# A change to a kernel

A Trainium2 kernel in Tile for eight cores. Each change is traced through the code before it is run; then its result is given, and at the end why.

## The inputs

From the reference program:

~~~python
kernel_name = 'mk_decoder_postln_d1_seqx_r4_54f300'
~~~

The reference program's inputs, by name, type and shape, before any split over the cores:

~~~text
x: bfloat16 [1, 2048, 256]
ctx_1024: bfloat16 [1, 1601, 256]
L0_attn_wq: bfloat16 [256, 256]
L0_attn_bq: bfloat16 [256]
L0_attn_wk: bfloat16 [256, 256]
L0_attn_bk: bfloat16 [256]
L0_attn_wv: bfloat16 [256, 256]
L0_attn_bv: bfloat16 [256]
L0_attn_wo: bfloat16 [256, 256]
L0_attn_bo: bfloat16 [256]
L0_xattn_learnable_matrix: bfloat16 [256, 256]
L0_ffn_shared_w1: bfloat16 [1024, 256]
L0_ffn_shared_w2: bfloat16 [256, 1024]
L0_ffn_experts_w1: bfloat16 [8, 1024, 256]
L0_ffn_experts_w2: bfloat16 [8, 256, 1024]
L0_ffn_gate_w: bfloat16 [8, 256]
~~~

## The kernel

This version passes the check below.

~~~python
from contextlib import ExitStack
import numpy as np
from concourse import mybir, bass
import ml_dtypes
BF = mybir.dt.bfloat16
F32 = mybir.dt.float32
AF = mybir.ActivationFunctionType
OP = mybir.AluOpType
PSUM = bass.MemoryType.PSUM
NKB = 16
LATE = 4
LO, HI = 1e-30, 1e34
UNITS = [[k] for k in range(8)] + [[8, 9], [10, 11, 12], [13, 14, 15]]
def input_shard_spec():
    return {}
def _mask_table():
    k = np.arange(128)[None, :, None]
    i = np.arange(16)[None, None, :]
    r = np.arange(8)[:, None, None]
    m = (k <= 8 * i + r).astype(np.float32)
    m = np.tile(m[:, :, None, :], (1, 1, 4, 1)).reshape(8, 128, 64)
    return m.astype(ml_dtypes.bfloat16)
def _limit_table():
    p = np.arange(128)[None, :, None]
    t = np.arange(2)[None, None, :]
    r = np.arange(8)[:, None, None]
    return (8 * (128 * t + p) + r).astype(np.float32)
def _const_table():
    par = (np.arange(128) % 32) // 16
    pm = np.stack([(par == 0) * 0.25, (par == 1) * 0.25], 1)
    cb = np.eye(256) - 1.0 / 256.0
    cb = cb.reshape(2, 128, 256).transpose(1, 0, 2).reshape(128, 512)
    rsc = np.where(np.arange(128) < 72, 1.0, 0.125)[:, None]
    m = np.concatenate([np.eye(128), cb, pm, rsc], 1)
    return m.astype(ml_dtypes.bfloat16)
def kernel(tc, ins, outs):
    nc = tc.nc
    V, A, PE, G, SP = nc.vector, nc.scalar, nc.tensor, nc.gpsimd, nc.sync
    ET = mybir.EngineType
    x = ins["x"]
    ctx = ins["ctx_1024"]
    masks_d = nc.inline_tensor(_mask_table(), name="masks_d")
    limit_d = nc.inline_tensor(_limit_table(), name="limit_d")
    const_d = nc.inline_tensor(_const_table(), name="const_d")
    def softmax_true_max(tc, sbt, KT, Qp, Vg, oT, ident, lim, kidx, every):
        with tc.tile_pool(name="fb", bufs=1) as fb, tc.tile_pool(name="fbs", bufs=1) as fs, \
                tc.tile_pool(name="psF", bufs=1, space=PSUM) as psF:
            on = fb.tile([128, 4, 2, 2, 2, 32], BF, name="on")
            oc = fb.tile([128, 4, 32], BF, name="oc")
            of = on[:].rearrange("p s h e t d -> p (s h e t d)")
            Qf = Qp[:].rearrange("p h e q -> p (h e q)")
            Kf = KT[:].rearrange("p h r k -> p (h r k)")
            Vf = Vg[:].rearrange("p r j (n h) -> p (r j) n h", h=16)
            G.iota(kidx[:], [[1, 2048]], base=0, channel_multiplier=0, allow_small_or_imprecise_dtypes=True)
            sm = every[:].rearrange("p t r d -> p (t r d)").bitcast(F32)
            V.memset(on[:], 0.0)
            q4, pq, ps = [hq.tile([128, 8, 256], BF, name="hT")[:].rearrange("p a b -> p (a b)") for _ in range(3)]
            q4 = q4[0:32, :].rearrange("p (s k) -> p s k", s=4)
            ps = ps[:, 0:1024].rearrange("p (k q) -> p k q", k=8)
            with tc.For_i(0, 2, head_align_engines=[]) as h:
                k4 = fs.tile([32, 4, 2048], BF, name="ks")
                for s in range(4):
                    A.dma_start(out=k4[:, s, :], in_=Kf[32 * s:32 * s + 32, bass.ds(h * 2048, 2048)])
                    A.dma_start(out=q4[:, s, :], in_=Qf[32 * s:32 * s + 32, bass.ds(h * 512, 512)])
                ks = k4[:].rearrange("p s k -> p (s k)")
                qs = q4.rearrange("p s k -> p (s k)")
                with tc.For_i(0, 4, head_align_engines=[]) as s, tc.For_i(0, 2, head_align_engines=[]) as e,                         tc.For_i(0, 2, head_align_engines=[]) as t:
                    sc = psF.tile([128, 2048], F32, name="sc")
                    for ch in range(4):
                        PE.matmul(sc[:, ch * 512:(ch + 1) * 512], qs[:, bass.ds(s * 512 + e * 256 + t * 128, 128)],
                                  ks[:, bass.ds(s * 2048 + ch * 512, 512)], start=True, stop=True)
                    V.tensor_scalar(sm, kidx[:], lim[:, bass.ds(t, 1)], -1e30, OP.is_gt, OP.mult)
                    V.tensor_tensor(sm, sm, sc[:], OP.add)
                    nm = fs.tile([128, 1], F32, name="nm")
                    V.reduce_max(nm[:], sm, axis=mybir.AxisListType.X)
                    V.tensor_scalar(nm[:], nm[:], -1.0, None, OP.mult)
                    A.activation(pq, sm, AF.Exp, bias=nm[:])
                    pa = fs.tile([128, 32], F32, name="pa")
                    V.memset(pa[:], 0.0)
                    with tc.For_i(0, 2, head_align_engines=[]) as g:
                        tq = psF.tile([128, 8, 128], BF, name="tq")
                        for kb in range(8):
                            PE.transpose(tq[:, kb, :], pq[:, bass.ds(g * 1024 + kb * 128, 128)], ident)
                        V.tensor_copy(ps[:], tq[:])
                        pv = psF.tile([128, 32], F32, name="pv")
                        for kb in range(8):
                            PE.matmul(pv[:].unsqueeze(2), ps[:, kb, :], Vf[:, bass.ds(g * 8 + kb, 1), :, bass.ds(h * 8 + s * 2 + e, 1)].rearrange("p k n h -> p (k n) h"), start=(kb == 0), stop=(kb == 7))
                        V.tensor_tensor(pa[:], pa[:], pv[:], OP.add)
                    rc = fs.tile([128, 1], F32, name="rc")
                    V.reciprocal(rc[:], pa[:, 16:17])
                    V.tensor_scalar(of[:, bass.ds(s * 256 + h * 128 + e * 64 + t * 32, 16)], pa[:, 0:16], rc[:], None, OP.mult)
            for t in range(2):
                to = psF.tile([128, 8, 128], BF, name="tq")
                for h in range(2):
                    for b in range(2):
                        for c in range(4):
                            V.tensor_copy(oc[:, c, :], on[:, 2 * b + c // 2, h, c % 2, t, :])
                        PE.transpose(to[:, 2 * h + b, :], oc[:].rearrange("p c d -> p (c d)"), ident)
                V.tensor_copy(oT[:, :, t * 128:(t + 1) * 128], to[:, 0:4, :])
    with ExitStack() as es:
        cp = es.enter_context(tc.tile_pool(name="const", bufs=1))
        wp = es.enter_context(tc.tile_pool(name="wts", bufs=1))
        sb = es.enter_context(tc.tile_pool(name="sb", bufs=1))
        xk = sb.tile([128, 2, 256], BF, name="xk")
        xl = sb.tile([128, 2, 256], BF, name="xl")
        xkT = sb.tile([128, 2, 256], BF, name="xkT")
        xlT = sb.tile([128, 2, 256], BF, name="xlT")
        Tn = sb.tile([128, 2, 256], BF, name="Tn")
        TT = sb.tile([128, 2, 2, 128], BF, name="TT")
        W1T = wp.tile([128, 2, 9, 1024], BF, name="W1T")
        W2T = wp.tile([128, 8, 9, 256], BF, name="W2T")
        mask = cp.tile([128, 64], BF, name="mask")
        cst = cp.tile([128, 643], BF, name="cst")
        ident = cst[:, 0:128]
        Cb = cst[:, 128:640].rearrange("p (c d) -> p c d", c=2)
        pm = cst[:, 640:642]
        rsc = cst[:, 642:643]
        wq = cp.tile([128, 2, 256], BF, name="wq")
        wk = cp.tile([128, 2, 256], BF, name="wk")
        wv = cp.tile([128, 2, 256], BF, name="wv")
        Lm = cp.tile([128, 2, 256], BF, name="Lm")
        bq = cp.tile([128, 2], BF, name="bq")
        bk = cp.tile([128, 2], BF, name="bk")
        bvb = cp.tile([128, 256], BF, name="bvb")
        bo = cp.tile([1, 256], BF, name="bo")
        gwT = cp.tile([128, 2, 8], BF, name="gwT")
        WoP = cp.tile([128, 4, 256], BF, name="WoP")
        avg = cp.tile([128, 128], BF, name="avg")
        WoPc = cp.tile([128, 4, 256], BF, name="WoPc")
        boc = cp.tile([1, 256], BF, name="boc")
        cs = cp.tile([128, 8], F32, name="cs")
        ones1 = cp.tile([1, 256], BF, name="ones1")
        nhalf = cp.tile([128, 2], F32, name="nhalf")
        Kl = sb.tile([128, 2, 256], BF, name="Kl")
        Vl = sb.tile([128, 2, 256], BF, name="Vl")
        Mp = sb.tile([128, 2, 256], BF, name="Mp")
        KT = sb.tile([128, 2, 8, 256], BF, name="KT")
        Vg = sb.tile([128, 8, 2, 512], BF, name="Vg")
        Mg = sb.tile([128, 8, 2, 256], BF, name="Mg")
        onr = sb.tile([128, 2, 16, 32], BF, name="onr")
        A.preload_act_table_set("gelu_and_others")
        pid = SP.partition_id()
        SP.dma_start(out=xk[:], in_=x[0, bass.ds(pid * 256, 256), :].rearrange("(t p) d -> p t d", p=128))
        xv = x[0].rearrange("(t p e) d -> e p t d", t=2, e=8)
        SP.dma_start(out=xl[:], in_=xv[bass.ds(pid, 1)].rearrange("e p t d -> (e p) t d"))
        SP.dma_start(out=Tn[:, 0, :], in_=ctx[0, bass.ds(pid * 200, 128), :])
        SP.dma_start(out=Tn[0:72, 1, :], in_=ctx[0, bass.ds(pid * 200 + 128, 72), :])
        SP.dma_start(out=Tn[72:73, 1, :], in_=ctx[0, 1600:1601, :])
        def wload(t, n):
            A.dma_start(out=t[:], in_=ins[n].rearrange("(c p) d -> p c d", p=128))
        def bload(t, n):
            G.dma_start(out=t[:], in_=ins[n].rearrange("(c p) -> p c", p=128))
        A.dma_start(out=cst[:], in_=const_d[:, :])
        wload(wk, "L0_attn_wk")
        bload(bk, "L0_attn_bk")
        wload(Lm, "L0_xattn_learnable_matrix")
        wload(wv, "L0_attn_wv")
        wload(wq, "L0_attn_wq")
        bload(bq, "L0_attn_bq")
        G.dma_start(out=bvb[:], in_=ins["L0_attn_bv"][:].partition_broadcast(128))
        wrm = cp.tile([128, 128], BF, name="wrm")
        V.memset(wrm[:], 0.5)
        onebits = float(np.array([0x3F803F80], np.uint32).view(np.float32)[0])
        Vo = Vg[:].rearrange("p r j d -> p (r j) d").bitcast(F32)
        V.memset(Vo[:, 0:8, 128:256], onebits)
        G.memset(Vo[:, 8:16, 128:256], onebits)
        lim = cp.tile([128, 2], F32, name="lim")
        kidx = cp.tile([128, 2048], F32, name="kidx")
        dum = cp.tile([128, 1], BF, name="dum")
        okm = cp.tile([128, 2, 16], BF, name="okm")
        ones_c = cp.tile([128, 1], BF, name="ones_c")
        flag = cp.tile([1, 1], mybir.dt.int32, name="flag")
        SP.dma_start(out=mask[:], in_=masks_d[bass.ds(pid, 1)].rearrange("e p f -> p (e f)"))
        V.memset(WoP[:], 0.0)
        V.memset(onr[:], 0.0)
        wo_v = ins["L0_attn_wo"].rearrange("(t c d) n -> c d t n", c=4, d=16)
        for c in range(4):
            SP.dma_start(out=WoP[32 * c:32 * c + 16, :, :], in_=wo_v[c])
        SP.dma_start(out=lim[:], in_=limit_d[bass.ds(pid, 1)].rearrange("e p f -> p (e f)"))
        SP.dma_start(out=bo[:], in_=ins["L0_attn_bo"].rearrange("(a d) -> a d", a=1))
        for c in range(2):
            SP.dma_start(out=gwT[:, c, :], in_=ins["L0_ffn_gate_w"][:, c * 128:(c + 1) * 128].rearrange("e p -> p e"))
        V.memset(ones1[:], 1.0)
        V.memset(nhalf[:], -0.5)
        V.memset(avg[:], 1.0 / 256.0)
        V.memset(ones_c[:], 1.0)
        g32 = sb.tile([128, 2, 256], F32, name="g32")
        gs = sb.tile([128, 2], F32, name="gs")
        rscf = sb.tile([128, 1], F32, name="rscf")
        V.tensor_copy(rscf[:], rsc)
        tact = sb.tile([128, 2, 256], BF, name="tact")
        Mb = cp.tile([128, 2, 256], BF, name="Mb")
        every = sb.tile([128, 2, 8, 256], BF, name="every")
        Qp = sb.tile([128, 2, 2, 256], BF, name="Qp")
        oT = sb.tile([128, 4, 256], BF, name="oT")
        hq = es.enter_context(tc.tile_pool(name="hq", bufs=6))
        sp = es.enter_context(tc.tile_pool(name="st2", bufs=2))
        psM = es.enter_context(tc.tile_pool(name="psM", bufs=1, space=PSUM))
        def pr_pre(pr, c):
            cc = slice(c * 128, (c + 1) * 128)
            o = pr[c][:, 0:256]
            for k in range(2):
                PE.matmul(o, Cb[:, k, cc], xlT[:, k, :], start=(k == 0), stop=False, skip_group_check=True)
            PE.matmul(o, boc[:, cc], ones1[:], start=False, stop=False, skip_group_check=True)
            for j in range(2):
                PE.matmul(o, WoPc[:, j, cc], oT[:, j, :], start=False, stop=False, skip_group_check=True)
        with tc.tile_pool(name="pts", bufs=6) as pts, \
                tc.tile_pool(name="psS", bufs=3, space=PSUM) as psS, \
                tc.tile_pool(name="psO", bufs=1, space=PSUM) as psO, \
                tc.manual_schedule(engines={ET.PE, ET.Activation, ET.DVE}):
            def qproj(h):
                q = psS.tile([128, 2, 512], F32, name="st")
                for c in range(2):
                    PE.matmul(q[:, 0, 0:256], wq[:, c, h * 128:(h + 1) * 128], xlT[:, c, :], start=(c == 0), stop=(c == 1))
                for e in range(2):
                    V.tensor_scalar(Qp[:, h, e, :], q[:, 0, 0:256], bq[:, h:h + 1], pm[:, e:e + 1], OP.add, OP.mult)
            def kproj(h):
                t = psS.tile([128, 2, 512], F32, name="st")
                for c in range(2):
                    PE.matmul(t[:, 0, 0:256], wk[:, c, h * 128:(h + 1) * 128], xkT[:, c, :], start=(c == 0), stop=(c == 1))
                V.tensor_scalar(Kl[:, h, :], t[:, 0, 0:256], bk[:, h:h + 1], None, OP.add)
            def vproj():
                t = psM.tile([128, 512], F32, name="pm")
                for j in range(2):
                    for c in range(2):
                        PE.matmul(t[:, j * 256:(j + 1) * 256], xkT[:, c, j * 128:(j + 1) * 128], wv[:, c, :], start=(c == 0), stop=(c == 1))
                for j in range(2):
                    V.tensor_tensor(Vl[:, j, :].rearrange("p (d h) -> p h d", h=16), t[:, j * 256:(j + 1) * 256].rearrange("p (h d) -> p h d", h=16),
                                    bvb[:].rearrange("p (h d) -> p h d", h=16), OP.add)
            n = (128, 73)
            def ttr():
                t = psS.tile([128, 2, 512], F32, name="st")
                t = t[:].bitcast(BF)
                for j in range(2):
                    for c in range(2):
                        PE.transpose(t[:, j, c * 128:c * 128 + n[j]], Tn[0:n[j], j, c * 128:(c + 1) * 128], ident[0:n[j], 0:n[j]])
                for j in range(2):
                    A.copy(TT[:, :, j, 0:n[j]], t[:, j, 0:256].rearrange("p (c k) -> p c k", c=2)[:, :, 0:n[j]])
            def tgelu():
                t = psS.tile([128, 2, 512], F32, name="st")
                for j in range(2):
                    for c in range(2):
                        PE.matmul(t[0:n[j], j, 0:256], TT[:, c, j, 0:n[j]], Lm[:, c, :], start=(c == 0), stop=(c == 1))
                for j in range(2):
                    A.activation(g32[0:n[j], j, :], t[0:n[j], j, 0:256], AF.Gelu, accum_out=gs[0:n[j], j:j + 1])
                A.preload_act_table_set("exp_and_others")
            def mpre():
                V.tensor_scalar(gs[:, 0:1], gs[:, 0:1], -1.0 / 256.0, None, OP.mult)
                V.tensor_scalar(gs[0:73, 1:2], gs[0:73, 1:2], -1.0 / 256.0, None, OP.mult)
                V.tensor_scalar(tact[:, 0, :], g32[:, 0, :], gs[:, 0:1], None, OP.add)
                V.tensor_scalar(tact[0:73, 1, :], g32[0:73, 1, :], gs[0:73, 1:2], rscf[0:73, :], OP.add, OP.mult)
            def mpart():
                t = psM.tile([128, 512], F32, name="pm")
                for c in range(2):
                    PE.matmul(t[:, c * 256:(c + 1) * 256], tact[:, 0, c * 128:(c + 1) * 128], Tn[:, 0, :], start=True, stop=False)
                    PE.matmul(t[:, c * 256:(c + 1) * 256], tact[0:73, 1, c * 128:(c + 1) * 128], Tn[0:73, 1, :], start=False, stop=True)
                V.tensor_copy(Mp[:], t[:].rearrange("p (c d) -> p c d", c=2))
            def msum(g):
                if g == 0:
                    mt.append(psM.tile([128, 512], F32, name="pm"))
                t = mt[0]
                PE.matmul(t[:], ident, Mg[:, g, :, :], start=(g == 0), stop=(g == 7))
                if g < 7:
                    return
                for c in range(2):
                    V.reduce_sum(cs[:, c:c + 1], t[:, c * 256:(c + 1) * 256], axis=mybir.AxisListType.X)
                V.tensor_scalar(cs[:, 0:2], cs[:, 0:2], -1.0 / 256.0, None, OP.mult)
                for c in range(2):
                    V.tensor_scalar(Mb[:, c, :], t[:, c * 256:(c + 1) * 256], cs[:, c:c + 1], None, OP.add)
            def center(j):
                w, o, nr = (WoP[:, j, :], WoPc[:, j, :], 128) if j < 4 else (bo[:], boc[:], 1)
                k = cs[0:nr, 2 + j:3 + j]
                V.reduce_sum(k, w, axis=mybir.AxisListType.X)
                V.tensor_scalar(k, k, -1.0 / 256.0, None, OP.mult)
                V.tensor_scalar(o, w, k, None, OP.add)
            steps = [(h, kbs) for h in range(2) for kbs in UNITS]
            NS = len(steps)
            fill = {i: [] for i in range(NS + 2)}
            def add(i, f, *a):
                fill[i].append((f, a))
            mt, prs = [], []
            for g, i in enumerate((8, 9, 11, 12, 13, 14, 15, 16)):
                add(i, msum, g)
            for j in range(5):
                add(2 + j, center, j)
            sts, pend, po = {}, {}, {}
            def S(i):
                h, kbs = steps[i]
                sts[i] = [psS.tile([128, 2, 512], F32, name="st") for _ in range(2)]
                off = 0
                for kb in kbs:
                    nq = 256 - 16 * kb
                    for s in range(4):
                        PE.matmul(sts[i][s // 2][:, s % 2, off:off + 2 * nq], KT[32 * s:32 * s + 32, h, kb // 2, (kb % 2) * 128:(kb % 2 + 1) * 128],
                                  Qp[32 * s:32 * s + 32, h, :, 16 * kb:256], start=True, stop=True, tile_position=(32 * s, 0))
                    off += 2 * nq
            def EX(i):
                h, kbs = steps[i]
                w = sum(2 * (256 - 16 * kb) for kb in kbs)
                pend[i] = []
                for p in range(2):
                    pt = pts.tile([128, 2, 512], BF, name="pt")
                    A.activation(pt[:, :, 0:w], sts[i][p][:, :, 0:w], AF.Exp)
                    o2 = 0
                    for kb in kbs:
                        nq = 256 - 16 * kb
                        v = pt[:, :, o2:o2 + 2 * nq].rearrange("p b (e q) -> p b e q", e=2)[:, :, :, 0:16]
                        V.tensor_tensor(v, v, mask[:].rearrange("p (b e q) -> p b e q", b=2, e=2), OP.mult)
                        o2 += 2 * nq
                    pend[i].append(pt)
            def PV(i):
                h, kbs = steps[i]
                if h not in po:
                    po[h] = psO.tile([128, 512], F32, name="po")
                for p in range(2):
                    pt = pend[i][p]
                    off = 0
                    for kb in kbs:
                        nq = 256 - 16 * kb
                        for c in range(4):
                            b, e = c // 2, c % 2
                            PE.matmul(po[h][32 * c:32 * c + 32, p * 256 + 16 * kb:(p + 1) * 256], Vh[:, kb, 8 * h + 4 * p + c::16],
                                      pt[:, b, off + e * nq:off + (e + 1) * nq], start=(kb == 0 and p == 0), stop=(kb == 15 and p == 1),
                                      tile_position=(0, 32 * c), skip_group_check=True)
                        off += 2 * nq
            def norm(h):
                tr = sb.tile([128, 16, 32], F32, name="tr")
                rl = sb.tile([128, 16], F32, name="rl")
                lc = sb.tile([128, 16], F32, name="lc")
                V.transpose(tr[:], po[h][:])
                V.tensor_scalar(lc[:], tr[:, :, 16], LO, HI, OP.max, OP.min)
                V.tensor_tensor(okm[:, h, :], lc[:], tr[:, :, 16], OP.is_equal)
                V.reciprocal(rl[:], tr[:, :, 16])
                V.tensor_tensor(onr[:, h, :, 0:16], tr[:, :, 0:16], rl[:].unsqueeze(2).to_broadcast([128, 16, 16]), OP.mult)
                if h == 0:
                    V.transpose(oT[:, 0:2, :], onr[:, 0, :, :])
            Vh = Vg[:].rearrange("p r j d -> p (r j) d")
            def xpose(dst, src, ev):
                t = psS.tile([128, 2, 512], F32, name="st")
                tb = t[:].bitcast(BF)[:, 0, 0:512].rearrange("p (c k) -> p c k", c=2)
                for k in range(2):
                    for c in range(2):
                        PE.transpose(tb[:, c, k * 128:(k + 1) * 128], src[:, k, c * 128:(c + 1) * 128], ident)
                ev(dst[:], tb)
            warm = psS.tile([128, 2, 512], F32, name="st")
            for _ in range(44):
                PE.matmul(warm[:, 0, 0:96], wrm[:], wrm[:, 0:96], start=True, stop=True)
            xpose(xkT, xk, V.tensor_copy)
            ttr()
            kproj(0)
            xpose(xlT, xl, A.copy)
            tgelu()
            qproj(0)
            vproj()
            kproj(1)
            qproj(1)
            with tc.collective(replica_groups=[list(range(8))], shared_outs=[KT[:], Vg[:], Mg[:]], sems=4) as cc:
                def send(i, dst, src, pat):
                    return cc.remote_dma_broadcast_einops(dst, src, remote_sem=cc.sems[i], repeat=pat)
                i0 = send(0, KT[:, 0], Kl[:, 0], "R p d -> S p R d")
                i1 = send(1, Vg[:, :, :, 0:256], Vl[:], "R p j d -> S p R j d")
                i2 = send(2, KT[:, 1], Kl[:, 1], "R p d -> S p R d")
                cc.wait_inc(cc.sems[0], i0, acquire=[KT[:, 0]])
                cc.wait_inc(cc.sems[1], i1, acquire=[Vg[:]])
                cc.wait_inc(cc.sems[2], i2, acquire=[KT[:, 1]])
                S(0)
                mpre()
                EX(0)
                S(1)
                mpart()
                i3 = send(3, Mg[:].rearrange("p r c d -> p r (c d)"), Mp[:].rearrange("p c d -> p (c d)"), "R p d -> S p R d")
                cc.wait_inc(cc.sems[3], i3, acquire=[Mg[:]])
            for e in range(9):
                s1 = ins["L0_ffn_shared_w1"][:, :] if e == 0 else ins["L0_ffn_experts_w1"][e - 1]
                s2 = ins["L0_ffn_shared_w2"][:, :] if e == 0 else ins["L0_ffn_experts_w2"][e - 1]
                SP.dma_start_transpose(out=W1T[:, :, e, :], in_=s1)
                SP.dma_start_transpose(out=W2T[:, :, e, :], in_=s2)
            for i in range(NS):
                if i > 0:
                    EX(i)
                    if i + 1 < NS:
                        S(i + 1)
                if i >= 1:
                    PV(i - 1)
                if i - 1 == 10:
                    norm(0)
                if i == NS - 1:
                    A.preload_act_table_set("silu_and_others")
                for f, a in fill[i]:
                    f(*a)
            PV(NS - 1)
            norm(1)
            pr = [psM.tile([128, 512], F32, name="pm")]
            pr_pre(pr, 0)
            fl = psS.tile([128, 2, 512], F32, name="st")[:, 0, :]
            PE.matmul(fl[0:1, 0:32], ones_c[:], okm[:].rearrange("p h j -> p (h j)"), start=True, stop=True)
            with nc.allow_low_precision(reason="counts up to 4096 are exact"):
                V.reduce_sum(flag[:], fl[0:1, 0:32], axis=mybir.AxisListType.X)
            V.transpose(oT[:, 2:4, :], onr[:, 1, :, :])
        psN = es.enter_context(tc.tile_pool(name="psN", bufs=1, space=PSUM, reuse_waits="tile"))
        pr.append(psN.tile([128, 512], F32, name="pn"))
        pr_pre(pr, 1)
        r1T = sb.tile([128, 2, 256], BF, name="r1T")
        x2 = sb.tile([128, 2, 256], BF, name="x2")
        x2T = sb.tile([128, 2, 256], BF, name="x2T")
        sq1 = sb.tile([128, 2, 256], BF, name="sq1")
        gts = sb.tile([128, 2, 8], F32, name="gts")
        acc = sb.tile([128, 2, 256], F32, name="acc")
        mine = sb.tile([128, 2, 256], BF, name="mine")
        def busy(psP, n):
            d = psP.tile([128, 512], F32, name="pd")
            for _ in range(4 * n):
                PE.matmul(d[:, 0:128], ident, W1T[:, 0, 0, 0:128], start=True, stop=True)
        def post(psP, warm):
            for c in range(2):
                for j in range(2, 4):
                    PE.matmul(pr[c][:, 0:256], WoPc[:, j, c * 128:(c + 1) * 128], oT[:, j, :], start=False,
                              stop=(j == 3), skip_group_check=True)
            V.tensor_copy(r1T[:, 0, :], pr[0][:, 0:256])
            A.copy(r1T[:, 1, :], pr[1][:, 0:256])
            warm and busy(psP, 1)
            A.activation(sq1[:], r1T[:], AF.Square, scale=float(np.sqrt(1e-5)))
            r2 = [psP.tile([128, 256], F32, name=f"pp{t}") for t in range(2)]
            v1 = pr[0][:, 256:258]
            mv = sp.tile([128, 2, 2], F32, name="mv")
            e1 = sp.tile([128, 2], F32, name="e1")
            rs = sp.tile([128, 2], F32, name="rs")
            for t in range(2):
                sl = slice(t * 128, (t + 1) * 128)
                for c in range(2):
                    PE.matmul(r2[t][:], r1T[:, c, sl], Mb[:, c, :], start=(c == 0), stop=False, skip_group_check=True)
                for c in range(2):
                    PE.matmul(r2[t][:, c * 128:(c + 1) * 128], r1T[:, c, sl], ident, start=False, stop=(c == 1), skip_group_check=True)
            for t in range(2):
                for c in range(2):
                    PE.matmul(v1[:, t:t + 1], sq1[:, c, t * 128:(t + 1) * 128], avg[:, 0:1], start=(c == 0), stop=(c == 1))
            for t in range(2):
                s6 = sp.tile([128, 6], F32, name="s6")
                V.bn_stats(s6[:], r2[t][:])
                V.bn_aggr(mv[:, t, :], s6[:])
                if t == 0:
                    V.tensor_scalar(e1[:], v1[:, 0:2], 1e-10, None, OP.add)
            V.tensor_tensor(rs[:], mv[:, :, 1], e1[:], OP.add)
            G.tensor_tensor(rs[:], rs[:], nhalf[:, 0:2], OP.pow)
            good = None
            if warm:
                good = nc.values_load(flag[:], min_val=0, max_val=4096)
                busy(psP, 4)
            V.tensor_scalar(x2[:, 0, :], r2[0][:], rs[:, 0:1], None, OP.mult)
            A.activation(x2[:, 1, :], r2[1][:], AF.Copy, scale=rs[:, 1:2])
            for t in range(2):
                pb = pr[t][:].bitcast(BF)[:, 0:256].rearrange("p (c d) -> p c d", c=2)
                for c in range(2):
                    PE.transpose(pb[:, c, :], x2[:, t, c * 128:(c + 1) * 128], ident)
                (V.tensor_copy if t == 0 else A.copy)(x2T[:, :, t * 128:(t + 1) * 128], pb)
            return good
        with tc.tile_pool(name="psP", bufs=1, space=PSUM) as psP, \
                tc.manual_schedule(engines={ET.PE, ET.Activation, ET.Pool, ET.DVE}):
            good = post(psP, True)
        with tc.If(good < 4096):
            softmax_true_max(tc, sb, KT, Qp, Vg, oT, ident, lim, kidx, every)
            pr_pre(pr, 0)
            pr_pre(pr, 1)
            with tc.tile_pool(name="psQ", bufs=1, space=PSUM) as psP:
                post(psP, False)
            for t in range(2):
                A.activation(dum[:], oT[:, 0, t * 128:t * 128 + 1], AF.Silu)
        with tc.tile_pool(name="psH", bufs=2, space=PSUM) as psH, \
                tc.tile_pool(name="psY", bufs=2, space=PSUM) as psY:
            hts = {}
            def gates():
                pg = pr[0]
                for t in range(2):
                    for c in range(2):
                        PE.matmul(pg[:, 8 * t:8 * t + 8], x2T[:, c, t * 128:(t + 1) * 128], gwT[:, c, :], start=(c == 0), stop=(c == 1))
                lg = sp.tile([128, 2, 8], F32, name="lg")
                m8 = sp.tile([128, 2, 8], F32, name="m8")
                nm = sp.tile([128, 2], F32, name="nm")
                th = sp.tile([128, 2, 8], F32, name="th")
                V.tensor_copy(lg[:], pg[:, 0:16].rearrange("p (t e) -> p t e", t=2))
                for t in range(2):
                    V.max(m8[:, t, :], lg[:, t, :])
                V.tensor_tensor(nm[:], m8[:, :, 0], m8[:, :, 1], OP.add)
                V.tensor_scalar(nm[:], nm[:], -0.5, None, OP.mult)
                return lg, m8, nm, th
            def gates2(lg, m8, nm, th):
                for t in range(2):
                    A.activation(th[:, t, :], lg[:, t, :], AF.Tanh, bias=nm[:, t:t + 1])
                    V.tensor_scalar(th[:, t, :], th[:, t, :], 1.0, 0.5, OP.add, OP.mult)
                    V.scalar_tensor_tensor(gts[:, t, :], lg[:, t, :], m8[:, t, 1:2], th[:, t, :], OP.is_ge, OP.mult)
            def g1(e):
                hT = hq.tile([128, 8, 256], BF, name="hT")
                hts[e] = hT
                for g in range(2):
                    ph = psH.tile([128, 4, 256], F32, name="ph")
                    for i in range(4):
                        hc = 4 * g + i
                        for c in range(2):
                            PE.matmul(ph[:, i, :], W1T[:, c, e, hc * 128:(hc + 1) * 128], x2T[:, c, :], start=(c == 0), stop=(c == 1))
                    A.activation(hT[:, 4 * g:4 * g + 4, :], ph[:], AF.Silu)
            def g2(e, ts=(0, 1)):
                for t in ts:
                    py = psY.tile([128, 256], F32, name="py")
                    for hc in range(8):
                        PE.matmul(py[:], hts[e][:, hc, t * 128:(t + 1) * 128], W2T[:, hc, e, :], start=(hc == 0), stop=(hc == 7))
                    if e == 0:
                        V.tensor_tensor(acc[:, t, :], py[:], x2[:, t, :], OP.add)
                    else:
                        V.scalar_tensor_tensor(acc[:, t, :], py[:], gts[:, t, e - 1:e], acc[:, t, :], OP.mult, OP.add)
            def ln3(t):
                s6 = sp.tile([128, 6], F32, name="s6")
                mv = sp.tile([128, 2], F32, name="mv")
                rs = sp.tile([128, 1], F32, name="rs")
                V.bn_stats(s6[:], acc[:, t, :])
                V.bn_aggr(mv[:], s6[:])
                V.tensor_scalar(rs[:], mv[:, 1:2], 1e-5, None, OP.add)
                G.tensor_tensor(rs[:], rs[:], nhalf[:, 0:1], OP.pow)
                return lambda: V.tensor_scalar(mine[:, t, :], acc[:, t, :], mv[:, 0:1], rs[:], OP.subtract, OP.mult)
            with tc.manual_schedule(engines={ET.PE, ET.Activation, ET.Pool, ET.DVE}):
                with tc.collective(replica_groups=[list(range(8))], shared_outs=[every[:]], sems=3) as cc:
                    g1(0)
                    gt = gates()
                    g1(1)
                    gates2(*gt)
                    g2(0)
                    for e in range(2, 9):
                        g1(e)
                        g2(e - 1, (0, 1) if e - 1 < LATE else (0,))
                    parts = ((0, 0, 128), (1, 0, 64), (1, 64, 128))
                    incs = []
                    def fin(k):
                        t, lo, hi = parts[k]
                        incs.append(cc.remote_dma_broadcast_einops(every[lo:hi, t], mine[lo:hi, t], remote_sem=cc.sems[k], repeat="R p d -> S p R d"))
                    g2(8, (0,))
                    sc = ln3(0)
                    g2(LATE, (1,))
                    sc()
                    fin(0)
                    for e in range(LATE + 1, 9):
                        g2(e, (1,))
                    ln3(1)()
                    fin(1)
                    fin(2)
                    for k, (t, lo, hi) in enumerate(parts):
                        cc.wait_inc(cc.sems[k], incs[k], acquire=[every[lo:hi, t]])
                ov = outs[0][0].rearrange("(t p r) d -> t p r d", t=2, p=128)
                for q, (t, lo, hi) in zip((SP, A, SP), parts):
                    q.dma_start(out=ov[t, lo:hi], in_=every[lo:hi, t])
~~~

## The check

Each version is built for the chip and then run in the instruction-level simulator with its race detector on. The run must end, and the outputs must be finite and agree with the reference within bounds. A version can fail by a data race, a semaphore race, a deadlock, NaN or inf, wrong values, a read of memory that it has not written, or a refusal by the build. The simulator fills memory that was never written with NaN and refuses most reads of bytes that still belong to an earlier tile. Tile gives a tile its slot at its first write; tiles of one tag take their slots in the order in which the code first writes them, while other ready work may be reordered; a deadlock over slots is found when the kernel is built. The race detector takes semaphore waits and drains, with what follows from them, as order. Queue order serves between TensorE's matmuls and transposes, except in the row-tile case below; on another engine it does not order a compute instruction's write after an earlier compute instruction's read, whatever the distance. It also counts as data races, when nothing orders them, two engines on one PSUM bank and 32-partition quadrant, reads included; two matmuls from different row tiles of one tiling mode into one bank and quadrant; and two Pool instructions in which different Q7 cores both read or both write the same 16 partitions, the cores being counted from each operand's start partition. A wait on an engine's compute instruction covers its earlier compute instructions. Most reads of SBUF or PSUM bytes last written under another tensor's name are refused, padding included.

## Change 1, to the kernel above

~~~diff
--- before.py
+++ after.py
@@ -25,13 +25,17 @@
     t = np.arange(2)[None, None, :]
     r = np.arange(8)[:, None, None]
     return (8 * (128 * t + p) + r).astype(np.float32)
+def _shift_matrix():
+    r = np.arange(128)
+    return (r[:, None] == (r[None, :] // 32) * 32 + 16 + r[None, :] % 16).astype(np.float32)
 def _const_table():
     par = (np.arange(128) % 32) // 16
     pm = np.stack([(par == 0) * 0.25, (par == 1) * 0.25], 1)
     cb = np.eye(256) - 1.0 / 256.0
     cb = cb.reshape(2, 128, 256).transpose(1, 0, 2).reshape(128, 512)
     rsc = np.where(np.arange(128) < 72, 1.0, 0.125)[:, None]
-    m = np.concatenate([np.eye(128), cb, pm, rsc], 1)
+    sel = (par == 1)[:, None] * 32.0
+    m = np.concatenate([np.eye(128), cb, pm, rsc, sel, _shift_matrix()], 1)
     return m.astype(ml_dtypes.bfloat16)
 def kernel(tc, ins, outs):
     nc = tc.nc
@@ -110,11 +114,12 @@
         W1T = wp.tile([128, 2, 9, 1024], BF, name="W1T")
         W2T = wp.tile([128, 8, 9, 256], BF, name="W2T")
         mask = cp.tile([128, 64], BF, name="mask")
-        cst = cp.tile([128, 643], BF, name="cst")
+        cst = cp.tile([128, 772], BF, name="cst")
         ident = cst[:, 0:128]
         Cb = cst[:, 128:640].rearrange("p (c d) -> p c d", c=2)
         pm = cst[:, 640:642]
         rsc = cst[:, 642:643]
+        shift = cst[:, 644:772]
         wq = cp.tile([128, 2, 256], BF, name="wq")
         wk = cp.tile([128, 2, 256], BF, name="wk")
         wv = cp.tile([128, 2, 256], BF, name="wv")
@@ -137,7 +142,7 @@
         KT = sb.tile([128, 2, 8, 256], BF, name="KT")
         Vg = sb.tile([128, 8, 2, 512], BF, name="Vg")
         Mg = sb.tile([128, 8, 2, 256], BF, name="Mg")
-        onr = sb.tile([128, 2, 16, 32], BF, name="onr")
+        onr = sb.tile([128, 16, 32], BF, name="onr")
         A.preload_act_table_set("gelu_and_others")
         pid = SP.partition_id()
         SP.dma_start(out=xk[:], in_=x[0, bass.ds(pid * 256, 256), :].rearrange("(t p) d -> p t d", p=128))
@@ -167,7 +172,7 @@
         lim = cp.tile([128, 2], F32, name="lim")
         kidx = cp.tile([128, 2048], F32, name="kidx")
         dum = cp.tile([128, 1], BF, name="dum")
-        okm = cp.tile([128, 2, 16], BF, name="okm")
+        okm = cp.tile([128, 16], BF, name="okm")
         ones_c = cp.tile([128, 1], BF, name="ones_c")
         flag = cp.tile([1, 1], mybir.dt.int32, name="flag")
         SP.dma_start(out=mask[:], in_=masks_d[bass.ds(pid, 1)].rearrange("e p f -> p (e f)"))
@@ -188,6 +193,13 @@
         gs = sb.tile([128, 2], F32, name="gs")
         rscf = sb.tile([128, 1], F32, name="rscf")
         V.tensor_copy(rscf[:], rsc)
+        sel = sb.tile([128, 1], F32, name="sel")
+        V.tensor_copy(sel[:], cst[:, 643:644])
+        cnt = sb.tile([128, 1], F32, name="cnt")
+        rl1 = sb.tile([128, 2, 256], BF, name="rl1")
+        ok1 = sb.tile([128, 2, 256], BF, name="ok1")
+        rls = sb.tile([128, 2, 256], BF, name="rls")
+        okc = sb.tile([128, 2, 256], BF, name="okc")
         tact = sb.tile([128, 2, 256], BF, name="tact")
         Mb = cp.tile([128, 2, 256], BF, name="Mb")
         every = sb.tile([128, 2, 8, 256], BF, name="every")
@@ -196,6 +208,13 @@
         hq = es.enter_context(tc.tile_pool(name="hq", bufs=6))
         sp = es.enter_context(tc.tile_pool(name="st2", bufs=2))
         psM = es.enter_context(tc.tile_pool(name="psM", bufs=1, space=PSUM))
+        r1T = sb.tile([128, 2, 256], BF, name="r1T")
+        x2 = sb.tile([128, 2, 256], BF, name="x2")
+        x2T = sb.tile([128, 2, 256], BF, name="x2T")
+        sq1 = sb.tile([128, 2, 256], BF, name="sq1")
+        gts = sb.tile([128, 2, 8], F32, name="gts")
+        acc = sb.tile([128, 2, 256], F32, name="acc")
+        mine = sb.tile([128, 2, 256], BF, name="mine")
         def pr_pre(pr, c):
             cc = slice(c * 128, (c + 1) * 128)
             o = pr[c][:, 0:256]
@@ -204,10 +223,68 @@
             PE.matmul(o, boc[:, cc], ones1[:], start=False, stop=False, skip_group_check=True)
             for j in range(2):
                 PE.matmul(o, WoPc[:, j, cc], oT[:, j, :], start=False, stop=False, skip_group_check=True)
+        def busy(d, n):
+            for _ in range(4 * n):
+                PE.matmul(d[:, 0:128], ident, W1T[:, 0, 0, 0:128], start=True, stop=True)
+        def post(pr, mk, warm):
+            d = mk() if warm else None
+            rt = mk()
+            for c in range(2):
+                for j in range(2, 4):
+                    PE.matmul(pr[c][:, 0:256], WoPc[:, j, c * 128:(c + 1) * 128], oT[:, j, :], start=False,
+                              stop=(j == 3), skip_group_check=True)
+            V.tensor_copy(r1T[:, 0, :], pr[0][:, 0:256])
+            A.copy(r1T[:, 1, :], pr[1][:, 0:256])
+            warm and busy(d[:, 0, :], 1)
+            A.activation(sq1[:], r1T[:], AF.Square, scale=float(np.sqrt(1e-5)))
+            r2 = [rt[:, t, 0:256] for t in range(2)]
+            if warm:
+                A.activation(okc[:], ok1[:], AF.Square, scale=1e34, accum_out=cnt[:])
+            v1 = pr[0][:, 256:258]
+            mv = sp.tile([128, 2, 2], F32, name="mv")
+            e1 = sp.tile([128, 2], F32, name="e1")
+            rs = sp.tile([128, 2], F32, name="rs")
+            for t in range(2):
+                sl = slice(t * 128, (t + 1) * 128)
+                for c in range(2):
+                    PE.matmul(r2[t], r1T[:, c, sl], Mb[:, c, :], start=(c == 0), stop=False, skip_group_check=True)
+                for c in range(2):
+                    PE.matmul(r2[t][:, c * 128:(c + 1) * 128], r1T[:, c, sl], ident, start=False, stop=(c == 1), skip_group_check=True)
+            for t in range(2):
+                for c in range(2):
+                    PE.matmul(v1[:, t:t + 1], sq1[:, c, t * 128:(t + 1) * 128], avg[:, 0:1], start=(c == 0), stop=(c == 1))
+            for t in range(2):
+                s6 = sp.tile([128, 6], F32, name="s6")
+                V.bn_stats(s6[:], r2[t])
+                V.bn_aggr(mv[:, t, :], s6[:])
+                if t == 0 and warm:
+                    V.tensor_scalar(cnt[:], cnt[:], 0.0, None, OP.is_equal)
+                if t == 0:
+                    V.tensor_scalar(e1[:], v1[:, 0:2], 1e-10, None, OP.add)
+            V.tensor_tensor(rs[:], mv[:, :, 1], e1[:], OP.add)
+            G.tensor_tensor(rs[:], rs[:], nhalf[:, 0:2], OP.pow)
+            good = None
+            if warm:
+                fl = pr[0][0:1, 260:277]
+                PE.matmul(fl[:, 0:16], ones_c[:], okm[:], start=True, stop=True)
+                PE.matmul(fl[:, 16:17], sel[:], cnt[:], start=True, stop=True)
+                with nc.allow_low_precision(reason="counts up to 4096 are exact"):
+                    V.reduce_sum(flag[:], fl, axis=mybir.AxisListType.X)
+                busy(d[:, 0, :], 4)
+                good = nc.values_load(flag[:], min_val=0, max_val=4096)
+            V.tensor_scalar(x2[:, 0, :], r2[0], rs[:, 0:1], None, OP.mult)
+            A.activation(x2[:, 1, :], r2[1], AF.Copy, scale=rs[:, 1:2])
+            for t in range(2):
+                pb = pr[t].bitcast(BF)[:, 0:256].rearrange("p (c d) -> p c d", c=2)
+                for c in range(2):
+                    PE.transpose(pb[:, c, :], x2[:, t, c * 128:(c + 1) * 128], ident)
+                (V.tensor_copy if t == 0 else A.copy)(x2T[:, :, t * 128:(t + 1) * 128], pb)
+            return good
         with tc.tile_pool(name="pts", bufs=6) as pts, \
                 tc.tile_pool(name="psS", bufs=3, space=PSUM) as psS, \
                 tc.tile_pool(name="psO", bufs=1, space=PSUM) as psO, \
-                tc.manual_schedule(engines={ET.PE, ET.Activation, ET.DVE}):
+                ExitStack() as ms:
+            ms.enter_context(tc.manual_schedule(engines={ET.PE, ET.Activation, ET.DVE}))
             def qproj(h):
                 q = psS.tile([128, 2, 512], F32, name="st")
                 for c in range(2):
@@ -283,6 +360,12 @@
                 add(i, msum, g)
             for j in range(5):
                 add(2 + j, center, j)
+            def prefill(c):
+                pr.append(psM.tile([128, 512], F32, name="pm")[:] if c == 0 else psS.tile([128, 2, 512], F32, name="st")[:, 0, :])
+                pr_pre(pr, c)
+            pr = []
+            add(18, prefill, 0)
+            add(21, prefill, 1)
             sts, pend, po = {}, {}, {}
             def S(i):
                 h, kbs = steps[i]
@@ -329,11 +412,11 @@
                 lc = sb.tile([128, 16], F32, name="lc")
                 V.transpose(tr[:], po[h][:])
                 V.tensor_scalar(lc[:], tr[:, :, 16], LO, HI, OP.max, OP.min)
-                V.tensor_tensor(okm[:, h, :], lc[:], tr[:, :, 16], OP.is_equal)
+                V.tensor_tensor(okm[:], lc[:], tr[:, :, 16], OP.is_equal)
                 V.reciprocal(rl[:], tr[:, :, 16])
-                V.tensor_tensor(onr[:, h, :, 0:16], tr[:, :, 0:16], rl[:].unsqueeze(2).to_broadcast([128, 16, 16]), OP.mult)
+                V.tensor_tensor(onr[:, :, 0:16], tr[:, :, 0:16], rl[:].unsqueeze(2).to_broadcast([128, 16, 16]), OP.mult)
                 if h == 0:
-                    V.transpose(oT[:, 0:2, :], onr[:, 0, :, :])
+                    V.transpose(oT[:, 0:2, :], onr[:])
             Vh = Vg[:].rearrange("p r j d -> p (r j) d")
             def xpose(dst, src, ev):
                 t = psS.tile([128, 2, 512], F32, name="st")
@@ -389,87 +472,33 @@
                 for f, a in fill[i]:
                     f(*a)
             PV(NS - 1)
-            norm(1)
-            pr = [psM.tile([128, 512], F32, name="pm")]
-            pr_pre(pr, 0)
-            fl = psS.tile([128, 2, 512], F32, name="st")[:, 0, :]
-            PE.matmul(fl[0:1, 0:32], ones_c[:], okm[:].rearrange("p h j -> p (h j)"), start=True, stop=True)
-            with nc.allow_low_precision(reason="counts up to 4096 are exact"):
-                V.reduce_sum(flag[:], fl[0:1, 0:32], axis=mybir.AxisListType.X)
-            V.transpose(oT[:, 2:4, :], onr[:, 1, :, :])
-        psN = es.enter_context(tc.tile_pool(name="psN", bufs=1, space=PSUM, reuse_waits="tile"))
-        pr.append(psN.tile([128, 512], F32, name="pn"))
-        pr_pre(pr, 1)
-        r1T = sb.tile([128, 2, 256], BF, name="r1T")
-        x2 = sb.tile([128, 2, 256], BF, name="x2")
-        x2T = sb.tile([128, 2, 256], BF, name="x2T")
-        sq1 = sb.tile([128, 2, 256], BF, name="sq1")
-        gts = sb.tile([128, 2, 8], F32, name="gts")
-        acc = sb.tile([128, 2, 256], F32, name="acc")
-        mine = sb.tile([128, 2, 256], BF, name="mine")
-        def busy(psP, n):
-            d = psP.tile([128, 512], F32, name="pd")
-            for _ in range(4 * n):
-                PE.matmul(d[:, 0:128], ident, W1T[:, 0, 0, 0:128], start=True, stop=True)
-        def post(psP, warm):
-            for c in range(2):
-                for j in range(2, 4):
-                    PE.matmul(pr[c][:, 0:256], WoPc[:, j, c * 128:(c + 1) * 128], oT[:, j, :], start=False,
-                              stop=(j == 3), skip_group_check=True)
-            V.tensor_copy(r1T[:, 0, :], pr[0][:, 0:256])
-            A.copy(r1T[:, 1, :], pr[1][:, 0:256])
-            warm and busy(psP, 1)
-            A.activation(sq1[:], r1T[:], AF.Square, scale=float(np.sqrt(1e-5)))
-            r2 = [psP.tile([128, 256], F32, name=f"pp{t}") for t in range(2)]
-            v1 = pr[0][:, 256:258]
-            mv = sp.tile([128, 2, 2], F32, name="mv")
-            e1 = sp.tile([128, 2], F32, name="e1")
-            rs = sp.tile([128, 2], F32, name="rs")
-            for t in range(2):
-                sl = slice(t * 128, (t + 1) * 128)
-                for c in range(2):
-                    PE.matmul(r2[t][:], r1T[:, c, sl], Mb[:, c, :], start=(c == 0), stop=False, skip_group_check=True)
-                for c in range(2):
-                    PE.matmul(r2[t][:, c * 128:(c + 1) * 128], r1T[:, c, sl], ident, start=False, stop=(c == 1), skip_group_check=True)
-            for t in range(2):
-                for c in range(2):
-                    PE.matmul(v1[:, t:t + 1], sq1[:, c, t * 128:(t + 1) * 128], avg[:, 0:1], start=(c == 0), stop=(c == 1))
-            for t in range(2):
-                s6 = sp.tile([128, 6], F32, name="s6")
-                V.bn_stats(s6[:], r2[t][:])
-                V.bn_aggr(mv[:, t, :], s6[:])
-                if t == 0:
-                    V.tensor_scalar(e1[:], v1[:, 0:2], 1e-10, None, OP.add)
-            V.tensor_tensor(rs[:], mv[:, :, 1], e1[:], OP.add)
-            G.tensor_tensor(rs[:], rs[:], nhalf[:, 0:2], OP.pow)
-            good = None
-            if warm:
-                good = nc.values_load(flag[:], min_val=0, max_val=4096)
-                busy(psP, 4)
-            V.tensor_scalar(x2[:, 0, :], r2[0][:], rs[:, 0:1], None, OP.mult)
-            A.activation(x2[:, 1, :], r2[1][:], AF.Copy, scale=rs[:, 1:2])
-            for t in range(2):
-                pb = pr[t][:].bitcast(BF)[:, 0:256].rearrange("p (c d) -> p c d", c=2)
-                for c in range(2):
-                    PE.transpose(pb[:, c, :], x2[:, t, c * 128:(c + 1) * 128], ident)
-                (V.tensor_copy if t == 0 else A.copy)(x2T[:, :, t * 128:(t + 1) * 128], pb)
-            return good
-        with tc.tile_pool(name="psP", bufs=1, space=PSUM) as psP, \
-                tc.manual_schedule(engines={ET.PE, ET.Activation, ET.Pool, ET.DVE}):
-            good = post(psP, True)
+            ms.close()
+            ms.enter_context(tc.manual_schedule(engines={ET.PE, ET.Activation, ET.Pool, ET.DVE}))
+            pl = psS.tile([128, 2, 512], F32, name="st")
+            for p in range(2):
+                with nc.allow_low_precision(reason="softmax weights are rounded to bf16 as well"):
+                    V.reciprocal(rl1[:, p, :], po[1][:, p * 256:(p + 1) * 256])
+                PE.matmul(pl[:, p, 0:256], shift, rl1[:, p, :], start=True, stop=True)
+            G.tensor_scalar(okc[:], rl1[:], 1.0 / HI, 1.0 / LO, OP.max, OP.min)
+            G.tensor_tensor(ok1[:], okc[:], rl1[:], OP.subtract)
+            for p in range(2):
+                A.copy(rls[:, p, :], pl[:, p, 0:256])
+                V.tensor_tensor(oT[:, 2 + p, :], po[1][:, p * 256:(p + 1) * 256], rls[:, p, :], OP.mult)
+            good = post(pr, lambda: psS.tile([128, 2, 512], F32, name="st"), True)
         with tc.If(good < 4096):
             softmax_true_max(tc, sb, KT, Qp, Vg, oT, ident, lim, kidx, every)
-            pr_pre(pr, 0)
-            pr_pre(pr, 1)
-            with tc.tile_pool(name="psQ", bufs=1, space=PSUM) as psP:
-                post(psP, False)
+            with tc.tile_pool(name="psQ", bufs=1, space=PSUM) as psQ:
+                pr = [psQ.tile([128, 512], F32, name=f"pq{c}")[:] for c in range(2)]
+                pr_pre(pr, 0)
+                pr_pre(pr, 1)
+                post(pr, lambda: psQ.tile([128, 2, 512], F32, name="st"), False)
             for t in range(2):
                 A.activation(dum[:], oT[:, 0, t * 128:t * 128 + 1], AF.Silu)
         with tc.tile_pool(name="psH", bufs=2, space=PSUM) as psH, \
                 tc.tile_pool(name="psY", bufs=2, space=PSUM) as psY:
             hts = {}
             def gates():
-                pg = pr[0]
+                pg = psM.tile([128, 512], F32, name="pm")
                 for t in range(2):
                     for c in range(2):
                         PE.matmul(pg[:, 8 * t:8 * t + 8], x2T[:, c, t * 128:(t + 1) * 128], gwT[:, c, :], start=(c == 0), stop=(c == 1))
~~~

### Trace

**Step 1. Hunks in order.**
- `_const_table`: adds `sel` (one column) and `_shift_matrix` (128 columns); `cst` goes from 643 to 772 columns.
- `onr` and `okm` lose their h dimension.
- New `sel`, `cnt`, `rl1`, `ok1`, `rls`, `okc`; `r1T` through `mine` are declared earlier.
- `busy` and `post` move up, and `post` takes `pr` and `mk`. Scratch is now tag `st`; the flag count goes into `pr[0]` columns 260:277.
- The schedule context goes into `ms`, closed and reopened with Pool added.
- `prefill` at fills 18 and 21: `pr[0]` in psM, `pr[1]` in a psS slot. psN and psP disappear.
- `norm(1)` becomes a reciprocal, a shift matmul and a product.
- The `If` body gets its own `pr` in psQ; `gates` takes a new psM tile.

**Step 2. Constants.** Widths are 128+512+2+1+1+128 = 772, so `cst[:, 643:644]` is `sel` and `cst[:, 644:772]` is `shift`. Column m of `shift` has its 1 at row 32(m//32)+16+m%16. For m=0 that is row 16, for m=17 row 17, for m=127 row 127. All are denominator rows, because `Vo[:, ..., 128:256]` sets bf16 columns 256:512 of `Vg` to one, which are d = 16..31.

**Step 3. Values of the new normalization.** `po[1]` has row 32c+d and column p*256+q. The old double 32×32 transpose returned that same layout to `oT[:, 2:4]`. The new line writes `oT[:, 2+p, :]` from columns p*256.., so head 8+4p+c lands in the same place. Rows d≥16 hold about 1 rather than 0. Do they leak? `WoP` is zero there after its memset, and `center` subtracts the mean of a zero row, so `WoPc` is zero too. The reciprocal is rounded to bf16, a small relative error.

**Step 4. 0 times infinity in the shift matmul?** `rl1` also holds reciprocals of numerator rows, which `shift` multiplies by 0. An exactly zero numerator would give inf, and hence NaN. Every column is written by kb = 0, and even a query seeing a single key has a numerator exp·v with a generic v. An exact zero is not expected from these inputs.

**Step 5. The flag.** `norm(0)` gives 128×16 = 2048. For par==1 rows, `okc` equals `rl1` when in range, so `ok1` is 0 and `cnt` is 0, then 1 after `is_equal`; 64 rows × 32 = 2048. The total is 4096, so the fallback is not taken. On par==0 rows a negative numerator gives `rl1` < 0, so `ok1` is about |rl1|, and `scale=1e34` squared overflows fp32. So `okc` and `cnt` hold inf on those rows. `V.tensor_scalar(cnt[:], cnt[:], 0.0, None, OP.is_equal)` turns this into 0 before the matmul, so neither 0·inf nor an infinite output follows. The stated check asks for finite outputs; whether an intermediate inf is refused is not visible. This remains a risk.

**Step 6. Slots of psS.** Two-bank tiles, three slots. At i=21 `EX(21)` still holds the two `sts[21]` tiles; the third slot, free after `EX(20)`, goes to `pr[1]`. Then `pl` and `d` take the two slots freed by `EX(21)`. `rt` is a fourth tile while `pr[1]` lives until the `x2T` copies. Is that a cycle? `pl` is last read by `A.copy(rls[:, p, :], ...)`, which precedes everything in `post` on Activation and needs nothing from `rt`. Slots come from a free pool, so `rt` can take that of `pl`. Under strict rotation `rt` would instead want the slot of `pr[1]` and hang; the allocator described here does not rotate.

**Step 7. psM.** One slot: `mt[0]` ends with the reads at fill 16, and `pr[0]` starts at 18. `oT[:, 0:2]` comes from `norm(0)` at i=11, and the centers run at fills 2 to 6, so `pr_pre` has its inputs. `pg` takes the slot after the `x2T` copy. Banks: psS 6 + psO 1 + psM 1 = 8; later psH 4 + psY 2 + psM 1 = 7; in the fallback psF 6 + 1, then psQ 4 + 1.

**Step 8. Accumulation bits.** The Trainium skill's PSUM page says a first matmul clears the bits of its whole bank in the written quadrants. `v1` and `fl` share the bank of `pr[0]`, but its group has stopped and been copied out by then. Each `r2[t]` has a bank to itself. The open groups of `pr[0]` and `pr[1]` lie apart from the banks of PV and S. All 17 columns of `fl` are written before `reduce_sum`.

**Step 9. Engines and order.** Pool touches only SBUF (`rl1`, `okc`, `ok1`), and the operands start at partition 0. `V.tensor_tensor` has one PSUM input, `po[1]`, with `rls` in SBUF. `sel` and `cnt` are both fp32. The Activation write of `okc` follows Pool's read of it through Tile's tracked dependency. Vector computes `cnt` between the two `bn_aggr` trips, PE then writes `fl`, Vector reduces, and the load of `flag` follows; nothing earlier in those queues waits on a later item. The removed `reuse_waits` went with psN itself.

**Step 10. SBUF bytes, largest at the fallback.** Padding is to 32 bytes.
- wts: 36864×2 = 73728.
- sb: 72000, including the four new 1024-byte tiles, `r1T` through `mine`, and `tr`, `rl`, `lc`.
- const: 21984 (`cst` 1568, `kidx` 8192).
- hq: 24576. st2: 704. Sum 192992.
- fb 2304 and fbs 16576 give 211872 against about 212,800.
- The main phase with pts 12288 is 205280.

It fits by about 1,000 bytes. Reserved bytes other than the descriptor scratch are not shown.

**Step 11. Names in the fallback.** `pr` is rebound to psQ slices before `pr_pre`; `post(..., False)` skips `d`, `cnt` and `fl`. `pr[t].bitcast` acts on access patterns in both calls. Each use finds its definition.

**Step 12. Weighing.** No unordered access or wrong layout was found. The riskiest new access is the first write of `rt`, closed by `A.copy(rls[:, p, :], pl[:, p, 0:256])`, which ends `pl`. Remaining doubts are the intermediate inf of `okc`, the slot choice and the margin of about 1,000 bytes. The forecast is a pass.

Verdict before the run: it passes the check (chance of passing: 62 in 100).

### Result

The version produced NaN or inf.

~~~text
concourse.bass_interp.WorkerFailure: Worker process crashed during simulation: 1 (exit code 1), 2 (exit code 1), 3 (exit code 1), 4 (exit code 1), 5 (exit code 1), 6 (exit code 1), 7 (exit code 1), 8 (exit code 1)
Worker 1 raised bass_rust.NonfiniteError: dt.bfloat16@ok1_185_set:[[512, 128], [1, 512]]_scaled_and_biased has 7 nonfinite elements, 0.01068115234375%
(The other workers' errors are in this exception's `raised`, and on stderr.)
~~~

## Trying a fix

Step 5 named this line. The message is about its scaled input: 7 of 65536 elements of `ok1`, size about 34000 or more, overflow fp32 times `scale=1e34`. A repair can bound `ok1`, keeping zeros and 1e-34 misses. Clamping at ±1e-17 on Pool also bounds the squares and `cnt`.

~~~diff
--- before.py
+++ after.py
@@ -482,4 +482,5 @@
             G.tensor_scalar(okc[:], rl1[:], 1.0 / HI, 1.0 / LO, OP.max, OP.min)
             G.tensor_tensor(ok1[:], okc[:], rl1[:], OP.subtract)
+            G.tensor_scalar(ok1[:], ok1[:], -1e-17, 1e-17, OP.max, OP.min)
             for p in range(2):
                 A.copy(rls[:, p, :], pl[:, p, 0:256])
~~~

After the clamp the scaled input is at most about 1e17, its square 1e34 and the sum of 512 squares about 5e36, all finite. Zeros stay zero, so the 64 denominator rows still give 2048 and the flag 4096. No tile or bank is added; Pool gains one in-place instruction that Tile orders. The remaining risk is a race or a wrong value later in `post` that the crash hid. Chance of passing: 84 in 100.

The patched version passed the check.

The run confirms that clamping `ok1` on Pool ends the overflow, and the later steps of `post` pass with it; the patched version was not run on a chip. The patch cures the fault: zeros stay zero, a miss stays nonzero, and scaled input, squares and `cnt` are finite. It gives up nothing of the change and adds one Pool instruction before the Square. The fallback's arm was not shown to run.

## Why change 1 failed

The rule is the check's own: NaN or inf is a failure beside wrong values, and this run shows that a value inside an instruction counts, before any output is written. A later `OP.is_equal` or a zero in `sel` comes too late. The kernel before the change had no such overflow in its range test, since its `okm` used `OP.is_equal` throughout, which yields 0 or 1.

On a chip, by the code, `is_equal` turns the overflowed `cnt` into 0 on rows where `sel` is 0 (not run).

The trace in hindsight. Step 5 reached the fault and left it open: it wrote that "whether an intermediate inf is refused is not visible". The check lists NaN or inf as a failure of its own, without limiting it to the outputs, and that should have weighed more. Because `po[1]` holds signed sums in its numerator rows, overflow is practically certain, yet step 12 listed it as one doubt among three, called the first write of `rt` the riskiest new access and forecast a pass.

Step 5 was right that the square overflows, but it missed that the scaled input of a few elements already does, which is what the message names.

The doubts of steps 6 and 10 were unfounded here: the patched version keeps those tiles and slots and builds. Step 4's finite `rl1` is supported as well, since the patched version still computes it.

To carry over. When a range test is rebuilt as subtract, scale and square, run the arithmetic for every row the instruction covers, including rows later masked by a zero weight. An overflow in an activation's scaled input fails this check even where a later comparison would discard it.
